# A change to a kernel

A Trainium2 kernel in raw Bass. Each change is traced through the code before it is run; then its result is given, and at the end why.

## The inputs

From the reference program:

~~~python
kernel_name = 'mk_cond_seq_d1_seqx_r4_0b3fc7'
_drawn_inputs = setup_inputs
def setup_inputs(seed: int=0):
    np.random.seed(seed)
    _w = jnp.asarray
    def _rec_inputs():
        import jax
        import jax.numpy as jnp
        _rk = jax.random.key(seed)
        x = -0.0003929 + 0.9999 * jax.random.normal(jax.random.fold_in(_rk, 1), (128, 64, 256), jnp.float32)
        _lenS = 64 - jax.random.randint(jax.random.fold_in(_rk, 7), (128,), 0, max(1, 64 // 4) + 1, jnp.int32)
        _lenS2 = 64 - jax.random.randint(jax.random.fold_in(_rk, 8), (128,), 0, max(1, 64 // 4) + 1, jnp.int32)
        cond_256 = -0.0209273 + 1.04763 * jax.random.normal(jax.random.fold_in(_rk, 11), (128, 64), jnp.float32)
        return (x, cond_256)
    x, cond_256 = _rec_inputs()
    def _L0_cond_setup():
        import jax, jax.numpy as jnp
        import numpy as np
        EPS = 1e-06
        def act_quant(x):
            scale = 127.0 / jnp.clip(jnp.max(jnp.abs(x), axis=-1, keepdims=True), 1e-05, None)
            return jnp.clip(jnp.round(x * scale), -128.0, 127.0) / scale
        def weight_quant(w):
            scale = 1.0 / jnp.clip(jnp.mean(jnp.abs(w)), 1e-05, None)
            return jnp.clip(jnp.round(w * scale), -1.0, 1.0) / scale
        key = jax.random.key(seed)
        k0, k1, k2, k3, k4 = jax.random.split(key, 5)
        B, S, D, FF, C = (4, 1024, 256, 1024, 64)
        return {'x': jax.random.normal(k0, (B, S, D), jnp.float32), 'cond': jax.random.normal(k1, (B, C), jnp.float32), 'norm_w': jax.random.normal(k2, (D, C), jnp.float32) * 0.02, 'up_w': jax.random.normal(k3, (2 * FF, D), jnp.float32) * 0.02, 'down_w': jax.random.normal(k4, (D, FF), jnp.float32) * 0.02}
    _L0_cond_all = _L0_cond_setup()
    _L0_cond_in = {k: v for k, v in _L0_cond_all.items() if k in ('norm_w', 'up_w', 'down_w')}
    del _L0_cond_all
    return {'x': x, 'cond_256': cond_256, 'L0_cond_norm_w': _L0_cond_in['norm_w'], 'L0_cond_up_w': _L0_cond_in['up_w'], 'L0_cond_down_w': _L0_cond_in['down_w']}
def setup_inputs(seed=0):
    import zlib
    import numpy as np
    out = dict(_drawn_inputs(seed))
    spreads = {}
    factors = {'cond_256': 8.0, 'L0_cond_norm_w': 8.0}
    for name, (base, spread) in spreads.items():
        noise = np.random.default_rng([zlib.crc32(name.encode()), seed]).standard_normal(out[name].shape)
        drawn = base * np.exp(spread * noise) if base else spread * noise
        out[name] = jnp.asarray(drawn.astype(out[name].dtype))
    for name, factor in factors.items():
        out[name] = (out[name] * factor).astype(out[name].dtype)
    return out
~~~

## The kernel

This version passes the check below. Parts that the changes do not touch are left out, as marked.

~~~python
import concourse.bass as bass
from concourse import mybir
from contextlib import ExitStack
def cond_bitlinear_ffn(nc: bass.Bass, x, cond_norm, up_wT, down_wT, out):
    fp32, fp16, bf16 = mybir.dt.float32, mybir.dt.float16, mybir.dt.bfloat16
    int16, int32 = mybir.dt.int16, mybir.dt.int32
    ALU, ACT, AX = mybir.AluOpType, mybir.ActivationFunctionType, mybir.AxisListType
    P = 128
    B, S, D = x.shape
    C = cond_norm.shape[0]
    FF = down_wT.shape[0]
    KD = D // P
    NF = FF // P
    NG = 4
    TOK = NG * P
    NT = B * S // TOK
    G = NT * NG
    BT = TOK // S
    SP_B = P // BT
    CW = 512
    NJ = FF // CW
    VAL, GATE = 0, 1
    AHEAD = 2
    F32G = 2
    XS, HS, QS, US, HA = 6, 3, 6, 3, 4
    DEQ = 16
    W0, W1 = 12, 62
    NP = (W1 - W0) // 2
    NPH = NJ * NP
    AS_HERE = (2, W1)
    A22, A11, A12 = 0, 1, 2
    S1, S2, S3, S4 = 0, 1, 2, 3
    EPS = 1e-6
    QMIN = 1e-5
    TINY = 1e-30
    TOP, H_ROOM = 2.0 ** 10, 2.0 ** -2
    EXP_BITS = 0x7F800000
    GRID = 2.0 ** -24
    x_tiles = x.rearrange("b s d -> (b s) d").rearrange("(t p n) d -> t p (n d)", p=P, n=NG)
    out_tiles = out.rearrange("b s d -> (b s) d").rearrange("(t p n) d -> t p (n d)", p=P, n=NG)
# ... lines 41 to 47 stand in the diff
    def paired(g):
        return W0 <= g < W1
    def hcount(g):
        return g + 1 - F32G if g < W0 else W0 - F32G + g - W1 + 1
    def hgroup(i):
        return i + F32G if i < W0 - F32G else W1 + i - (W0 - F32G)
    def unit(g, j):
        if g < F32G:
            return F32G * j + g
        return NJ * g + j if g < W0 else NJ * W0 + NJ * (g - W1) + j
    def before(u):
        return u - US + 1
    def last_early(place):
        last = NJ * W0 - 1
        return last - (last - place) % US + 1
    scale_dram = nc.dram_tensor("scale_dram", [B, D], fp32).ap()
    ctx = ExitStack()
    with ctx:
        def sb(name, shape, dt):
            return ctx.enter_context(nc.sbuf_tensor(name, shape, dt))
        def pb(name, shape, dt=fp32):
            return ctx.enter_context(nc.psum_tensor(name, shape, dt))
        def sem(name):
            return ctx.enter_context(nc.semaphore(name))
        ident = sb("ident", [P, P], fp32)
        ident_16 = sb("ident_16", [P, P], fp16)
        ones = sb("ones", [P, P], fp32)
        half_neg = sb("half_neg", [P, NG], fp32)
# ... lines 76 to 86 stand in the diff
        top = sb("top", [4, NJ], fp32)
        top_low = sb("top_low", [4, NJ], fp32)
        top_pow = sb("top_pow", [4, NJ], fp32)
        top_diag = sb("top_diag", [4, NJ, 4], fp32)
        power = sb("power", [P, 1 + 2 * NJ], fp32)
        recip = sb("recip", [P, 1 + 2 * NJ], fp32)
        comp = sb("comp", [P, NJ, 2], fp32)
        ratio = sb("ratio", [P, 2], fp32)
        least = sb("least", [P, 1], fp32)
        w_in = sb("w_in", [P, NJ, 2, KD, CW], fp32)
        w_hi = sb("w_hi", [P, NJ, 2, KD, CW], fp16)
        w_lo = sb("w_lo", [P, NJ, 2, KD, CW], fp16)
        wt_hi = sb("wt_hi", [P, NJ, 2, KD, CW], fp16)
        wt_lo = sb("wt_lo", [P, NJ, 2, KD, CW], fp16)
        wj_hi = sb("wj_hi", [P, 3, CW], fp16)
        wj_lo = sb("wj_lo", [P, 3, CW], fp16)
        dw = sb("dw", [P, NF, D], fp32)
        dw_abs = sb("dw_abs", [P, NF, D], bf16)
        dw_int = sb("dw_int", [P, NF, D], int16)
        dw_q = sb("dw_q", [P, NF, D], bf16)
        dsum = sb("dsum", [P, 1], fp32)
        dmean = sb("dmean", [P, 1], fp32)
        drec = sb("drec", [P, 1], fp32)
        dunit = sb("dunit", [P, 3], fp32)
        x_sb = sb("x_sb", [P, XS, NG, D], fp32)
        squares_out = sb("squares_out", [P, 2, NG, D], bf16)
# ... lines 113 to 116 left out
        h = sb("h", [P, 2, D], fp32)
        h_hl = sb("h_hl", [P, 2, 2, D], fp16)
# ... lines 119 to 138 left out
        y_out = sb("y_out", [P, 2, NG, D], fp32)
# ... lines 140 to 145 left out
        u_last = unit(G - 1, NJ - 1)
        last_bank = {G - 3: ps_val[unit(G - 1, 0) % US], G - 2: ps_gate[unit(G - 1, 1) % US]}
# ... lines 148 to 151 left out
        cond_loaded = sem("cond_loaded")
        w_loaded = [[sem(f"w_loaded{j}{s}") for s in range(2)] for j in range(NJ)]
# ... lines 154 to 165 left out
        pair_sum = sem("pair_sum")
        own_hi = sem("own_hi")
        own_lo = sem("own_lo")
        sums_hi = sem("sums_hi")
        sums_lo = sem("sums_lo")
        wt_sum = sem("wt_sum")
        wt_hi_ready = sem("wt_hi_ready")
        wt_ready = sem("wt_ready")
        ratio_ready = sem("ratio_ready")
        wj_ready = sem("wj_ready")
        one_ready = sem("one_ready")
        cross_ready = sem("cross_ready")
        u2_ready = sem("u2_ready")
        u3_ready = sem("u3_ready")
        gate_a_ready = sem("gate_a_ready")
        gate_b_ready = sem("gate_b_ready")
        val_a_ready = sem("val_a_ready")
        one_copied = sem("one_copied")
        cross_copied = sem("cross_copied")
        gelu_a_ready = sem("gelu_a_ready")
        gelu_b_ready = sem("gelu_b_ready")
        u2_crossed = sem("u2_crossed")
        val_b_ready = sem("val_b_ready")
# ... lines 189 to 194 stand in the diff
        lo_ready = sem("lo_ready")
        y_summed = sem("y_summed")
        setup_step = sem("setup_step")
        rep_ready = sem("rep_ready")
        scaleT_ready = sem("scaleT_ready")
        hT32_ready = sem("hT32_ready")
        scale_ready = sem("scale_ready")
        scale0_ready = sem("scale0_ready")
        wmax_ready = sem("wmax_ready")
        top_ready = sem("top_ready")
        recip_ready = sem("recip_ready")
        comp_ready = sem("comp_ready")
        wlo_ready = sem("wlo_ready")
        drec_ready = sem("drec_ready")
        dw_ready = sem("dw_ready")
        rms_s_ready = sem("rms_s_ready")
        hmul_ready = sem("hmul_ready")
        h_ready = sem("h_ready")
        tmax_ready = sem("tmax_ready")
        tclip_ready = sem("tclip_ready")
        trec_ready = sem("trec_ready")
        deq_ready = sem("deq_ready")
        q_half = sem("q_half")
        q_ready = sem("q_ready")
        ident16_ready = sem("ident16_ready")
# ... lines 220 to 244 left out
        def _(sp):
            def load_w(j, s):
                sp.dma_start(w_in[:, j, s, :, :], up_wT[:, j, s, :, :]).then_inc(w_loaded[j][s], 16)
            def load_x(t):
                if t >= XS:
                    sp.wait_ge(y_summed, NG * (t - XS + 1))
                sp.dma_start(x_sb[:, t % XS, :, :].rearrange("p n d -> p (n d)"), x_tiles[t, :, :])\
                    .then_inc(x_loaded[t % XS], 16)
            def load_scale(t):
                if t == 1:
                    sp.wait_ge(scale_stored, 16)
                if t >= 2:
                    last = NG * (t - 1) - 1
                    if paired(last):
                        sp.wait_ge(pair_mul, last - W0 + 1)
                    else:
                        sp.wait_ge(hmul_ready, hcount(last))
                rows = scale_dram[BT * t:BT * (t + 1), :].unsqueeze(1).broadcast_to([BT, SP_B, D])
                sp.dma_start(scale_tok[:, t % 2, :], rows).then_inc(scale_loaded[t % 2], 16)
            def turn_h(g):
                i = hcount(g) - 1
                sp.wait_ge(lo_ready, hcount(g))
                if i >= HS:
                    sp.wait_ge(val_ready, unit(hgroup(i - HS), NJ - 1) + 1)
                sp.dma_start_transpose(out=hT[:, i % HS, :, :, :].rearrange("p s k t -> p (s k) t"),
                                       in_=h_hl[:, g % 2, :, :].rearrange("p s d -> p (s d)"))\
                    .then_inc(hT_loaded[i % HS], 16)
            def turn_own(i):
                sp.wait_ge(own_lo, i + 1)
                if i >= 2:
                    sp.wait_ge(gate_b_ready, NJ * (i - 1))
                sp.dma_start_transpose(out=ownT[:, i % 2, :, :, :].rearrange("p s b t -> p (s b) t"),
                                       in_=own_hl[:, i % 2, :, :, :].rearrange("p s b t -> p (s b t)"))\
                    .then_inc(own_loaded[i % 2], 16)
            def turn_sums(i):
                sp.wait_ge(sums_lo, i + 1)
                if i >= 2:
                    sp.wait_ge(val_a_ready, NJ * (i - 1))
                sp.dma_start_transpose(out=sumsT[:, i % 2, :, :, :].rearrange("p s b t -> p (s b) t"),
                                       in_=sums_hl[:, i % 2, :, :, :].rearrange("p s b t -> p (s b t)"))\
                    .then_inc(sums_loaded[i % 2], 16)
            def turn_q(g):
                sp.wait_ge(q_ready, g + 1)
                if g >= QS:
                    sp.wait_ge(y_ready, g - QS + 1)
                sp.dma_start_transpose(out=qT[:, g % QS, :, :], in_=q_grid[:, g % 2, :])\
                    .then_inc(qT_loaded[g % QS], 16)
            def store(t):
# ... lines 293 to 301 stand in the diff
            load_w(1, GATE)
            load_w(1, VAL)
            load_x(1)
            sp.wait_ge(scale_ready, 1)
            sp.dma_start(scale_dram, scale_nat[:, :]).then_inc(scale_stored, 16)
            turn_h(2)
            load_scale(1)
            turn_h(3)
            sp.dma_start(dw[:, :, :], down_wT.rearrange("(f p) d -> p f d", p=P)).then_inc(dw_loaded, 16)
            load_x(2)
            def loads(g):
                t, n = g // NG, g % NG
                if n == (0 if paired(g) else 2) and t + 2 < NT:
                    load_scale(t + 2)
                if g in (4, 6, 9):
                    load_x({4: 3, 6: 4, 9: 5}[g])
                done, before = downed(g - 2) // NG, downed(g - 3) // NG
                for i in range(before, min(done, NT - 1)):
                    store(i)
                    if i + XS < NT:
                        load_x(i + XS)
            def turn_quantised(g):
                for i in range(quantised(g - 1), min(quantised(g), G - 1)):
                    turn_q(i)
# ... lines 326 to 333 left out
            for i in range(NP):
# ... lines 335 to 338 left out
                else:
                    turn_h(W1)
                    turn_h(W1 + 1)
# ... lines 342 to 346 left out
            turn_quantised(W1 - 1)
            for g in range(W1, G + 2):
                if g + AHEAD < G:
# ... lines 350 to 352 left out
            for n in range(NG):
                if n < NG - 1:
                    sp.wait_ge(y_summed, NG * (NT - 1) + n + 1)
                else:
                    sp.wait_ge(last_y, 1)
                sp.dma_start(out_tiles[NT - 1, :, n * D:(n + 1) * D], y_out[:, (NT - 1) % 2, n, :])\
                    .then_inc(y_stored[(NT - 1) % 2], 16)
            sp.wait_ge(y_stored[0], 16 * (NT // 2))
            sp.wait_ge(y_stored[1], 16 * (NT // 2 - 1 + NG))
        @block.gpsimd
        def _(pool):
# ... lines 364 to 408 left out
                                        ALU.subtract).then_inc(own_lo, 1)
            def sums_low(i):
                pool.wait_ge(sums_hi, i + 1)
                nc.gpsimd.tensor_tensor(sums_hl[:, i % 2, 1, :, :], sums[:, i % 2, :, :], sums_hl[:, i % 2, 0, :, :],
                                        ALU.subtract).then_inc(sums_lo, 1)
            def h_b(p):
                g, j = W0 + 2 * (p // NJ) + 1, p % NJ
                pool.wait_ge(val_b_ready, p + 1)
                pool.wait_ge(gelu_b_ready, p + 1)
                pool.wait_ge(q_ready, g - HA + 1)
                nc.gpsimd.tensor_tensor(act_h[:, g % HA, j, :], val_b[:, p % 2, :], gel[:, 2 + p % 2, :], ALU.mult)\
                    .then_inc(h_b_ready, 1)
            def weight_sums(j):
                pool.wait_ge(wlo_ready, 2 * j + 2)
                pool.wait_ge(whi_ready, 2 * j + 2)
                pool.wait_ge(val_ready, NJ * F32G)
                pool.wait_ge(w_first, 16)
                for s in (GATE, VAL):
                    pool.wait_ge(w_loaded[j][s], 16)
                (g0, g1), (v0, v1) = [[w_in[:, j, s, k, :] for k in range(KD)] for s in (GATE, VAL)]
                nc.gpsimd.tensor_tensor(g0, v0, g0, ALU.subtract).then_inc(wt_sum, 1)
                pool.wait_ge(wt_sum, 4 * j + 1)
                nc.gpsimd.tensor_tensor(v0, v1, v0, ALU.subtract).then_inc(wt_sum, 1)
                pool.wait_ge(wt_sum, 4 * j + 2)
                nc.gpsimd.tensor_tensor(v1, v1, g0, ALU.subtract).then_inc(wt_sum, 1)
                pool.wait_ge(wt_sum, 4 * j + 3)
                nc.gpsimd.tensor_tensor(g1, g1, v1, ALU.subtract).then_inc(wt_sum, 1)
            nc.gpsimd.memset(half_neg[:, :], -0.5).then_inc(const_ready, 1)
            nc.gpsimd.memset(eps[:, :], EPS).then_inc(const_ready, 1)
            nc.gpsimd.memset(ident[:, :], 0.0).then_inc(const_ready, 1)
            nc.gpsimd.memset(ones[:, :], 1.0).then_inc(const_ready, 1)
            pool.wait_ge(const_ready, 4)
            nc.gpsimd.affine_select(out=ident[:, :], in_=ident[:, :], compare_op=ALU.not_equal, fill=1.0,
                                    base=0, pattern=[[-1, P]], channel_multiplier=1).then_inc(const_ready, 1)
            nc.gpsimd.memset(tmax_last[:, :], QMIN).then_inc(ident16_ready, 1)
            pool.wait_ge(const_ready, 5)
            nc.gpsimd.tensor_copy(ident_16[:, :], ident[:, :]).then_inc(ident16_ready, 1)
            rms_of(0, 0, F32G)
            rms_of(0, F32G, NG)
            low_part(2)
            low_part(3)
            rms_of(1)
            def next_rms(g):
                if g % NG == 1 and g // NG + 1 < NT:
                    rms_of(g // NG + 1)
            for g in range(F32G, W0):
                if g + AHEAD < W0:
                    low_part(g + AHEAD)
                else:
                    pair_sums(g + AHEAD - W0)
                    own_low(g + AHEAD - W0)
                    sums_low(g + AHEAD - W0)
                next_rms(g)
                if g in (3, 4):
                    weight_sums(g - 3)
            rms_of(W0 // NG + 1)
            for p in range(NPH):
                i, g = p // NJ, W0 + p
                if p % NJ == 0:
                    if p:
                        h_b(p - 1)
                    if i + 2 < NP:
                        pair_sums(i + 2)
                    elif i + 2 == NP:
                        low_part(W1)
                        low_part(W1 + 1)
# ... lines 475 to 483 left out
            for g in range(W1, G - AHEAD):
                low_part(g + AHEAD)
        @block.scalar
        def _(act):
            def square(t, n):
# ... lines 489 to 494 left out
                return nc.scalar.activation(squares_out[:, t % 2, n, :], x_sb[:, t % XS, n, :], ACT.Square,
                                            scale=D ** -0.5, accum_out=msq[:, t % 2, n:n + 1])
# ... lines 497 to 502 left out
            def w_high(j):
                act.wait_ge(recip_ready, 1 + j)
                for s in (GATE, VAL):
                    col = 1 + 2 * j + (s if j == 0 else 0)
                    nc.scalar.activation(w_hi[:, j, s, :, :], w_in[:, j, s, :, :], ACT.Copy,
                                         scale=recip[:, col:col + 1]).then_inc(whi_ready, 1)
            def gelu(g, j):
                u = unit(g, j)
                if g < F32G:
                    act.wait_ge(rms_ready, 1)
                    scale = rms[:, 0, g:g + 1]
                else:
                    scale = comp[:, j, GATE:GATE + 1]
                if g == F32G:
                    act.wait_ge(comp_ready, j + 1)
                if NJ * W0 <= u < NJ * W0 + US:
                    if u % US == 2:
                        act.wait_ge(h_b_ready, NPH - 1)
                    else:
                        act.wait_ge(h_a_ready, NPH - 1 + u % US)
                elif u >= US:
                    act.wait_ge(h_ready, before(u))
                act.wait_ge(gate_ready, u + 1)
                nc.scalar.activation(gel[:, u % US, :], ps_gate[u % US][:, :], ACT.Gelu, scale=scale)\
                    .then_inc(gelu_ready, 1)
# ... lines 528 to 555 left out
                    .then_inc(gelu_a_ready, 1)
            def gelu_b(p):
                if p >= 2:
                    act.wait_ge(h_b_ready, p - 1)
                elif p == 0:
                    act.wait_ge(h_ready, last_early(2))
                act.wait_ge(gate_b_ready, p + 1)
                nc.scalar.activation(gel[:, 2 + p % 2, :], ps_grow[p % 2][:, :], ACT.Gelu, scale=comp[:, 1, GATE:GATE + 1])\
                    .then_inc(gelu_b_ready, 1)
            def quantise_here(g):
                if g == AS_HERE[0]:
                    act.wait_ge(q_ready, g)
                act.wait_ge(qT_loaded[(g - 2) % QS], 16 * ((g - 2) // QS + 1))
                act.wait_ge(trec_ready, g + 1)
                nc.scalar.activation(q_grid[:, g % 2, :], act_h[:, g % HA, :, :].rearrange("p j c -> p (j c)"), ACT.Copy,
                                     scale=trec[:, g % 2:g % 2 + 1]).then_inc(q_ready, 1)
            def weight_sum_high(j, s):
                act.wait_ge(wt_sum, 4 * (j + 1))
                act.wait_ge(recip_ready, 2)
                nc.scalar.activation(wt_hi[:, j, s, :, :], w_in[:, j, s, :, :], ACT.Copy, scale=recip[:, 3:4])\
                    .then_inc(wt_hi_ready, 1)
            def last_take():
                act.wait_ge(last_turned[0], 1)
                nc.scalar.copy(qT_last[:, 0:NF // NJ, :].rearrange("p f t -> p (f t)").bitcast(int16),
# ... lines 580 to 585 stand in the diff
            square(0, 1).then_inc(msq_ready, 1)
            square(0, 2)
            square(0, 3).then_inc(msq_ready, 1)
            gelu(0, 0)
            gelu(1, 0)
            w_high(0)
            high_part(2)
            high_part(3)
            square(1, 0)
            square(1, 1)
            gelu(0, 1)
            square(1, 2)
            square(1, 3).then_inc(msq_ready, 1)
            gelu(1, 1)
            w_high(1)
            def squares(t, n):
                if 2 <= t < NT:
                    square(t, n)
                    ins = square(t, n + 1)
                    if n == 2:
                        ins.then_inc(msq_ready, 1)
            for g in range(F32G, W0):
                if g > F32G:
                    gelu(g - 1, 1)
# ... lines 610 to 631 left out
                gelu(g, 0)
                for i in range(max(AS_HERE[0], quantised(g - 1)), quantised(g)):
                    quantise_here(i)
            gelu(W0 - 1, 1)
# ... lines 636 to 640 left out
            for p in range(NPH):
                i, g = p // NJ, W0 + p
                copy_one(p)
                copy_cross(p)
                if p:
                    gelu_b(p - 1)
                gelu_a(p)
                for n in range(quantised(g - 1), quantised(g)):
                    quantise_here(n)
                if p % NJ == 0:
                    if i + 2 < NP:
                        own_high(i + 2)
                    elif i + 2 == NP:
                        high_part(W1)
                else:
                    if i + 2 < NP:
                        sums_high(i + 2)
                    elif i + 2 == NP:
                        high_part(W1 + 1)
                if p == 0:
                    one_square(g // NG + 2, 0)
                one_square((g + 1) // NG + 2, (g + 1) % NG)
            for g in range(W1, G + 1):
                if W1 < g:
# ... lines 665 to 676 stand in the diff
            count = [0]
            def chain(ins):
                count[0] += 1
                ins.then_inc(setup_step, 1)
                dve.wait_ge(setup_step, count[0])
            def power_of_two(i, lo, hi):
                n = hi - lo
                dve.wait_ge(row_ready, i + 1)
                chain(nc.vector.tensor_reduce(top[0:n, i:i + 1], ps_chain[0:n, 0:P], AX.X, ALU.max))
                chain(nc.vector.tensor_scalar(top_low[0:n, i:i + 1], top[0:n, i:i + 1], TINY, 1.0 / TOP, ALU.max, ALU.mult))
                chain(nc.vector.tensor_scalar(top_pow[0:n, i:i + 1].bitcast(int32), top_low[0:n, i:i + 1].bitcast(int32),
                                              EXP_BITS, None, ALU.bitwise_and))
                nc.vector.tensor_scalar(top_diag[0:n, i, 0:n], ident[0:n, 0:n], top_pow[0:n, i:i + 1], None, ALU.mult)\
                    .then_inc(top_ready, 1)
            def take_power(i, lo, hi):
                dve.wait_ge(spread_ready, i + 1)
                nc.vector.reciprocal(recip[:, lo:hi], ps_chain[:, P:P + hi - lo]).then_inc(recip_ready, 1)
                chain(nc.vector.tensor_copy(power[:, lo:hi], ps_chain[:, P:P + hi - lo]))
            def weight_comp(j):
                lo = 1 + 2 * j
                both = power[:, lo:lo + 2] if j == 0 else power[:, lo:lo + 1].broadcast_to([P, 2])
                nc.vector.tensor_scalar(comp[:, j, :], both, power[:, 0:1], 1.0 / H_ROOM, ALU.mult, ALU.mult)\
                    .then_inc(comp_ready, 1)
            def joint_weights():
# ... lines 701 to 710 left out
            def weight_sum_low(j, s):
                dve.wait_ge(wt_hi_ready, 2 * j + (1 if s == GATE else 2))
                nc.vector.scalar_tensor_tensor(wt_lo[:, j, s, :, :], w_in[:, j, s, :, :], recip[:, 3:4],
                                               wt_hi[:, j, s, :, :], ALU.mult, ALU.subtract).then_inc(wt_ready, 1)
            def first_scale():
                dve.wait_ge(scaleT_summed, 1)
                nc.vector.tensor_scalar(scaleT[:, :, :].rearrange("p k b -> p (k b)"), ps_scaleT[:, 0:KD * BT], 1.0, None,
                                        ALU.add).then_inc(scaleT_ready, 1)
                dve.wait_ge(scaleT_ready, 1)
            def take_xT(g):
                dve.wait_ge(xT_turned, g + 1)
                nc.vector.tensor_tensor(hT32[:, g, :, :].rearrange("p k (b s) -> p (k b) s", s=SP_B),
                                        ps_xT[g][:, 0:D].rearrange("p (c s) -> p c s", s=SP_B),
                                        scaleT[:, :, :].rearrange("p k b -> p (k b)").unsqueeze(2)
                                        .broadcast_to([P, KD * BT, SP_B]), ALU.mult).then_inc(hT32_ready, 1)
            def scale_max():
                dve.wait_ge(nat_summed, 1)
                nc.vector.tensor_scalar(scale_nat[:, :], ps_nat[:, 0:D], 1.0, None, ALU.add).then_inc(scale_ready, 1)
# ... lines 729 to 731 left out
            def scale_first_tile():
                dve.wait_ge(rep_summed, 1)
                nc.vector.tensor_scalar(scale_tok[:, 0, :], ps_rep[:, 0:D], 1.0, None, ALU.add)\
                    .then_inc(scale0_ready, 1)
            def weight_max(j, s):
                col = 1 + 2 * j + s
                if j == 0 and s == GATE:
                    dve.wait_ge(w_first, 16)
                dve.wait_ge(w_loaded[j][s], 16)
                nc.vector.tensor_reduce(maxima[:, col:col + 1], w_in[:, j, s, :, :], AX.XY, ALU.max,
                                        apply_absolute_value=True).then_inc(wmax_ready, 1)
                if j == 1 and s == VAL:
                    dve.wait_ge(wmax_ready, 5)
                    nc.vector.tensor_reduce(maxima[:, 5:6], maxima[:, 1:5], AX.X, ALU.max).then_inc(wmax_ready, 1)
            def weight_low(j, s):
                col = 1 + 2 * j + (s if j == 0 else 0)
                dve.wait_ge(whi_ready, 2 * j + (1 if s == GATE else 2))
                nc.vector.scalar_tensor_tensor(w_lo[:, j, s, :, :], w_in[:, j, s, :, :], recip[:, col:col + 1],
# ... lines 750 to 810 left out
            def token_scale(g):
                i = g % 2
                if paired(g):
                    dve.wait_ge((h_a_ready, h_b_ready)[(g - W0) % 2], NJ * ((g - W0) // 2 + 1))
                else:
                    dve.wait_ge(h_ready, unit(g, NJ - 1) + 1)
                nc.vector.tensor_reduce(tmax[:, i:i + 1], act_h[:, g % HA, :, :], AX.XY, ALU.max,
                                        apply_absolute_value=True).then_inc(tmax_ready, 1)
                dve.wait_ge(tmax_ready, g + 1)
                low = least[:, 0:1] if paired(g) else QMIN / (127.0 * GRID)
                nc.vector.tensor_scalar(tclip[:, i:i + 1], tmax[:, i:i + 1], 1.0 / (127.0 * GRID), low, ALU.mult, ALU.max)\
                    .then_inc(tclip_ready, 1)
                if AS_HERE[0] <= g - 2 < AS_HERE[1]:
                    dve.wait_ge(q_ready, g - 1)
                dve.wait_ge(tclip_ready, g + 1)
                nc.vector.reciprocal(trec[:, i:i + 1], tclip[:, i:i + 1]).then_inc(trec_ready, 1)
            def dequant_scale(g):
                if g >= DEQ:
                    dve.wait_ge(y_summed, g - DEQ + 1)
                n = 2 if g == G - 1 else 1 if paired(g) else 0
                nc.vector.tensor_scalar(deq[:, g % DEQ:g % DEQ + 1], tclip[:, g % 2:g % 2 + 1], dunit[:, n:n + 1], None,
                                        ALU.mult).then_inc(deq_ready, 1)
# ... lines 833 to 841 left out
            def quantise_last():
                g = G - 1
# ... lines 844 to 847 left out
            def sum_y(g):
# ... lines 849 to 853 left out
                nc.vector.scalar_tensor_tensor(y_out[:, t % 2, n, :], y_bank(g)[:, 0:D], deq[:, g % DEQ:g % DEQ + 1],
                                               x_sb[:, t % XS, n, :], ALU.mult, ALU.add).then_inc(y_summed, 1)
            def sum_downed(g):
                for i in range(downed(g - 2), min(downed(g - 1), G - 1)):
                    sum_y(i)
            def last_part(lo, hi, i):
                u = unit(G - 1, NJ - 1)
                dve.wait_ge(gelu_ready, u + 1)
                dve.wait_ge(last_half, i + 1)
                nc.vector.scalar_tensor_tensor(act_h[:, (G - 1) % HA, NJ - 1, lo:hi], ps_val[(u + i) % US][:, 0:hi - lo],
# ... lines 864 to 866 left out
                nc.vector.tensor_reduce(tmax_last[:, 1 + i:2 + i], act_h[:, (G - 1) % HA, NJ - 1, lo:hi], AX.X, ALU.max,
                                        apply_absolute_value=True).then_inc(last_max, 1)
            def last_group():
                g, i = G - 1, (G - 1) % 2
                dve.wait_ge(ident16_ready, 1)
                dve.wait_ge(h_ready, unit(G - 1, 0) + 1)
# ... lines 873 to 878 left out
                dve.wait_ge(tclip_ready, g + 1)
                nc.vector.reciprocal(trec[:, i:i + 1], tclip[:, i:i + 1]).then_inc(trec_ready, 1)
                quantise_last()
                dequant_scale(g)
                sum_y(g - 4)
                dve.wait_ge(last_turned[1], 1)
                nc.vector.tensor_copy(qT_last[:, NF // NJ:NF, :].rearrange("p f t -> p (f t)").bitcast(int16),
                                      ps_gate[(u_last + 2) % US][:, :].bitcast(int16)[:, 0:CW]).then_inc(last_qT[1], 1)
                sum_y(g - 3)
                sum_y(g - 2)
                sum_y(g - 1)
                dve.wait_ge(deq_ready, g + 1)
                dve.wait_ge(y_ready, g + 1)
                nc.vector.scalar_tensor_tensor(y_out[:, (NT - 1) % 2, NG - 1, :], ps_y[g % 2][:, 0:D],
                                               deq[:, g % DEQ:g % DEQ + 1], x_sb[:, (NT - 1) % XS, NG - 1, :],
                                               ALU.mult, ALU.add).then_inc(last_y, 1)
            def down_weight_mean():
                dve.wait_ge(dtotal_ready, 1)
                chain(nc.vector.tensor_scalar(dmean[:, :], ps_y[1][:, 0:1], 1.0 / (D * FF), QMIN, ALU.mult, ALU.max))
                nc.vector.reciprocal(drec[:, :], dmean[:, :]).then_inc(drec_ready, 1)
                nc.vector.tensor_copy(dunit[:, 0:1], dmean[:, :])
                nc.vector.tensor_scalar(dunit[:, 1:2], dmean[:, :], comp[:, 1, GATE:GATE + 1], None, ALU.mult)
                chain(nc.vector.tensor_scalar(dunit[:, 2:3], dmean[:, :], 1.0 / (127.0 * GRID), None, ALU.mult))
            def ternary_down_weights():
                dve.wait_ge(dwint_ready, 1)
# ... lines 904 to 911 stand in the diff
            take_xT(0)
            take_xT(1)
            scale_max()
            weight_max(0, GATE)
# ... lines 916 to 921 stand in the diff
            scale_h(2)
# ... lines 923 to 929 stand in the diff
            weight_low(0, VAL)
            take_power(1, 3, 4)
            combine(1, 0)
            weight_comp(1)
            dve.wait_ge(recip_ready, 2)
# ... lines 935 to 942 stand in the diff
                    if not AS_HERE[0] <= i < AS_HERE[1]:
                        quantise(i)
            for g in range(F32G, W0):
                if g + AHEAD < W0:
                    scale_h(g + AHEAD)
                else:
                    scale_h(2 * (g + AHEAD) - W0)
                    scale_h(2 * (g + AHEAD) - W0 + 1)
                combine(g - 1, 1)
                if g == 4:
                    down_weight_mean()
                    dequant_scale(0)
                quantise_step(g)
                sum_downed(g)
                combine(g, 0)
                if g == 5:
                    ternary_down_weights()
                    weight_sum_low(0, GATE)
                if g == 6:
                    weight_sum_low(0, VAL)
                if g == 7:
                    joint_weights()
                if g in (9, 10):
                    weight_sum_low(1, (GATE, VAL)[g - 9])
            combine(W0 - 1, 1)
            for p in range(NPH):
                i, g = p // NJ, W0 + p
                if p:
                    h_a(p - 1)
                for n in range(quantised(g - 1), quantised(g)):
                    token_scale(n)
                    dequant_scale(n)
                u2_cross(p)
                sum_downed(g)
                if p % NJ == 0:
                    if i + 2 < NP:
                        scale_h(g + 4)
                        scale_h(g + 5)
                    elif i + 2 == NP:
                        scale_h(W1)
                        scale_h(W1 + 1)
                u3_cross(p)
            h_a(NPH - 1)
            for g in range(W1, G):
# ... lines 987 to 995 stand in the diff
        def _(pe):
            def keep_awake(n):
                for _ in range(n):
                    nc.tensor.matmul(ps_awake[:, 0:CW // 2], awake[:, 0:P], awake[:, :], start=True, stop=True)
            def first_scale():
                for k in range(KD):
                    ins = nc.tensor.matmul(ps_scaleT[:, k * BT:(k + 1) * BT], norm_sb[:, k * P:(k + 1) * P],
                                           cond_sb[:, 0:BT], start=True, stop=True)
                ins.then_inc(scaleT_summed, 1)
            def turn_x(g):
                pe.wait_ge(x_first[g], 16)
                for k in range(KD):
                    ins = nc.tensor.transpose(ps_xT[g][:, k * P:(k + 1) * P], x_sb[:, 0, g, k * P:(k + 1) * P], ident[:, :])
                ins.then_inc(xT_turned, 1)
            def rows(i, lo, hi, ready):
                pe.wait_ge(wmax_ready, ready)
                if i >= 1:
                    pe.wait_ge(recip_ready, i)
                nc.tensor.transpose(ps_chain[0:hi - lo, 0:P], maxima[:, lo:hi], ident[:, :]).then_inc(row_ready, 1)
            def spread(i, lo, hi):
                pe.wait_ge(top_ready, i + 1)
                n = hi - lo
                nc.tensor.matmul(ps_chain[:, P:P + n], ones[0:n, :], top_diag[0:n, i, 0:n], start=True, stop=True)\
                    .then_inc(spread_ready, 1)
            def project_f32(bank, g, j, s):
                for k in range(KD):
                    if g == 0:
                        pe.wait_ge(w_first if j == 0 and s == GATE and k == 0 else w_loaded[j][s], 16)
                    ins = nc.tensor.matmul(bank[:, :], hT32[:, g, k, :], w_in[:, j, s, k, :], start=(k == 0),
# ... lines 1025 to 1085 left out
            def half(g, j, s):
                u = unit(g, j)
                if NJ * W0 <= u < NJ * W0 + US:
                    n = u % US
                    if s == GATE:
                        pe.wait_ge(*((gelu_b_ready, NPH - 1 + n) if n < 2 else (gelu_a_ready, NPH - 1)))
                    else:
                        pe.wait_ge(*((h_a_ready, NPH - 1 + n) if n < 2 else (gelu_a_ready, NPH)))
                elif u >= US:
                    pe.wait_ge(gelu_ready if s == GATE else h_ready, before(u))
                if g < F32G:
                    if j == 0 and s == GATE:
                        pe.wait_ge(hT32_ready, g + 1)
                else:
                    if g == F32G:
                        pe.wait_ge(whi_ready, 2 * j + (1 if s == GATE else 2))
                    if j == 0 and s == GATE:
                        i = hcount(g) - 1
                        pe.wait_ge(hT_loaded[i % HS], 16 * (i // HS + 1))
                into = project_f32 if g < F32G else project
                if s == GATE:
                    into(ps_gate[u % US], g, j, s).then_inc(gate_ready, 1)
                else:
                    into(ps_val[u % US], g, j, s).then_inc(val_ready, 1)
            def last_val():
                g, j = G - 1, NJ - 1
# ... lines 1112 to 1122 left out
            def last_turn():
                pe.wait_ge(ident16_ready, 2)
                pe.wait_ge(gelu_ready, unit(G - 1, NJ - 1) + 1)
# ... lines 1126 to 1132 left out
            def last_down():
                g = G - 1
                pe.wait_ge(y_summed, G - 4)
                for f in range(NF):
                    if f % (NF // NJ) == 0:
                        pe.wait_ge(last_qT[f // (NF // NJ)], 1)
                    ins = nc.tensor.matmul(ps_y[g % 2][:, 0:D], qT_last[:, f, :], dw_q[:, f, :], start=(f == 0),
                                           stop=(f == NF - 1))
                ins.then_inc(y_ready, 1)
            def down(g):
                if g == 0:
                    pe.wait_ge(dw_ready, 1)
                if g == G - 3:
                    pe.wait_ge(h_ready, unit(G - 1, 0) + 1)
                elif g == G - 2:
                    pe.wait_ge(gelu_ready, unit(G - 1, 1) + 1)
                elif g >= 2:
                    pe.wait_ge(y_summed, g - 1)
                pe.wait_ge(qT_loaded[g % QS], 16 * (g // QS + 1))
                for f in range(NF):
                    ins = nc.tensor.matmul(y_bank(g)[:, 0:D], qT[:, g % QS, f, :], dw_q[:, f, :], start=(f == 0),
                                           stop=(f == NF - 1))
                ins.then_inc(y_ready, 1)
            pe.wait_ge(awake_ready, 1)
# ... lines 1157 to 1179 stand in the diff
            half(1, 1, GATE)
            spread(1, 5, 6)
            half(1, 1, VAL)
            def downs(g):
                for i in range(downed(g - 1), min(downed(g), G - 1)):
                    if i == G - 2:
                        last_turn()
                    down(i)
            def step(g):
                for j in range(NJ):
                    half(g, j, GATE)
                    if g == W1 and j == 0:
                        product_four(NPH - 1)
                    if g < G - 1 or j < NJ - 1:
                        half(g, j, VAL)
                    else:
                        last_val()
            for g in range(F32G, W0):
                step(g)
                if g == 3:
                    pe.wait_ge(dsum_ready, 1)
                    nc.tensor.matmul(ps_y[1][:, 0:1], ones[:, :], dsum[:, :], start=True, stop=True)\
                        .then_inc(dtotal_ready, 1)
# ... lines 1203 to 1205 left out
            for g in range(W1, G):
                step(g)
                downs(g)
            downs(G)
# ... lines 1210 to 1214 left out
def kernel(x, cond_256, L0_cond_norm_w, L0_cond_up_w, L0_cond_down_w):
# ... lines 1216 to 1220 left out
    laid_out = {
        "x": _np.ascontiguousarray(x),
        "cond_norm": _np.ascontiguousarray(_np.concatenate([_np.asarray(cond_256).T, _np.asarray(L0_cond_norm_w).T], 1)),
        "up_wT": chunks_first(_np.ascontiguousarray(L0_cond_up_w)),
# ... lines 1225 to 1232 left out
~~~

## The check

Each version is built for the chip and then run in the instruction-level simulator with its race detector on. The run must end, and the outputs must be finite and agree with the reference within bounds. A version can fail by a data race, a semaphore race, a deadlock, NaN or inf, wrong values, a read of memory that it has not written, or a refusal by the build. The simulator fills memory that was never written with NaN and refuses most reads of bytes that still belong to an earlier tile.

## Change 1, to the kernel above

~~~diff
--- before.py
+++ after.py
@@ -41,7 +41,7 @@
     def quantised(g):
         if g < 8:
             return max(0, g - 2)
-        return min(G, g - 1 if g < W1 else g)
+        return min(G, g - 1 if g <= W1 else g)
     def downed(g):
         behind = 5 if g < 10 else 4 if g < W1 else 3 if g < G else 0
         return max(0, min(G, g - behind))
@@ -76,11 +76,11 @@
         eps = sb("eps", [P, NG], fp32)
         awake = sb("awake", [P, CW // 2], bf16)
         table = sb("table", [P, 1], fp32)
-        cn_sb = sb("cn_sb", [C, B + D], fp32)
+        cn_sb = sb("cn_sb", [P, B + D], fp32)
         cond_sb, norm_sb = cn_sb[:, 0:B], cn_sb[:, B:B + D]
         scaleT = sb("scaleT", [P, KD, BT], fp32)
         hT32 = sb("hT32", [P, F32G, KD, P], fp32)
-        cond_rep = sb("cond_rep", [C, BT, SP_B], fp32)
+        cond_rep = sb("cond_rep", [P, BT, SP_B], fp32)
         scale_nat = sb("scale_nat", [P, D], fp32)
         scale_tok = sb("scale_tok", [P, 2, D], fp32)
         maxima = sb("maxima", [P, 2 + 2 * NJ], fp32)
@@ -189,6 +189,7 @@
         h_a_ready = sem("h_a_ready")
         h_b_ready = sem("h_b_ready")
         awake_ready = sem("awake_ready")
+        cn_padded = sem("cn_padded")
         const_ready = sem("const_ready")
         rms_step = sem("rms_step")
         rms_ready = sem("rms_ready")
@@ -293,9 +294,8 @@
                 sp.wait_ge(y_summed, NG * (t + 1))
                 sp.dma_start(out_tiles[t, :, :], y_out[:, t % 2, :, :].rearrange("p n d -> p (n d)"))\
                     .then_inc(y_stored[t % 2], 16)
-            sp.dma_start(cn_sb[:, :], cond_norm).then_inc(cond_loaded, 16)
+            sp.dma_start(cn_sb[0:C, :], cond_norm).then_inc(cond_loaded, 16)
             sp.dma_start(w_in[:, 0, GATE, 0, :], up_wT[:, 0, GATE, 0, :]).then_inc(w_first, 16)
-            sp.dma_start(w_in[:, 0, GATE, 1, :], up_wT[:, 0, GATE, 1, :]).then_inc(w_loaded[0][GATE], 16)
             load_w(0, VAL)
             sp.dma_start(x_sb[:, 0, F32G:NG, :].rearrange("p n d -> p (n d)"), x_tiles[0, :, F32G * D:NG * D])\
                 .then_inc(x_loaded[0], 16)
@@ -580,6 +580,8 @@
                                ps_gate[(u_last + 1) % US][:, :].bitcast(int16)[:, 0:CW]).then_inc(last_qT[0], 1)
             for n in range(F32G):
                 nc.scalar.dma_start(x_sb[:, 0, n, :], x_tiles[0, :, n * D:(n + 1) * D]).then_inc(x_first[n], 16)
+                if n == 0:
+                    nc.scalar.dma_start(w_in[:, 0, GATE, 1, :], up_wT[:, 0, GATE, 1, :]).then_inc(w_loaded[0][GATE], 16)
             act.wait_ge(const_ready, 1)
             nc.scalar.activation(table[:, :], half_neg[:, 0:1], ACT.Gelu).then_inc(table_ready, 1)
             square(0, 0)
@@ -665,12 +667,13 @@
                     gelu(g - 1, 1)
                 if g + AHEAD < G:
                     high_part(g + AHEAD)
-                if g < G:
+                if g == W1:
                     gelu(g, 0)
-                if g == W1:
                     gelu_b(NPH - 1)
                 for i in range(quantised(g - 1), min(quantised(g), AS_HERE[1])):
                     quantise_here(i)
+                if W1 < g < G:
+                    gelu(g, 0)
             last_take()
         @block.vector
         def _(dve):
@@ -904,8 +907,10 @@
                 nc.vector.tensor_scalar(dw_q[:, :, :], dw_int[:, :, :], 1.0, -1.0, ALU.min, ALU.max)\
                     .then_inc(dw_ready, 1)
             nc.vector.memset(awake[:, :], 1.0).then_inc(awake_ready, 1)
+            nc.vector.memset(cn_sb[C:P, :], 0.0).then_inc(cn_padded, 1)
+            dve.wait_ge(cn_padded, 1)
             dve.wait_ge(cond_loaded, 16)
-            nc.vector.tensor_copy(cond_rep[:, :, :], cond_sb[:, 0:BT].unsqueeze(2).broadcast_to([C, BT, SP_B]))\
+            nc.vector.tensor_copy(cond_rep[:, :, :], cond_sb[:, 0:BT].unsqueeze(2).broadcast_to([P, BT, SP_B]))\
                 .then_inc(rep_ready, 1)
             dve.wait_ge(const_ready, 5)
             first_scale()
@@ -916,6 +921,7 @@
             scale_first_tile()
             weight_max(0, VAL)
             power_of_two(0, 0, 3)
+            weight_max(1, GATE)
             take_power(0, 0, 3)
             dve.wait_ge(recip_ready, 1)
             scale_rms()
@@ -923,7 +929,6 @@
             weight_comp(0)
             scale_h(3)
             combine(0, 0)
-            weight_max(1, GATE)
             weight_max(1, VAL)
             weight_low(0, GATE)
             power_of_two(1, 5, 6)
@@ -935,8 +940,8 @@
             weight_low(1, GATE)
             combine(0, 1)
             weight_low(1, VAL)
-            def quantise_step(g):
-                for i in range(quantised(g - 1), quantised(g)):
+            def quantise_step(g, skip=0):
+                for i in range(quantised(g - 1) + skip, quantised(g)):
                     token_scale(i)
                     if g >= 4:
                         dequant_scale(i)
@@ -987,9 +992,11 @@
                 if g + AHEAD < G:
                     scale_h(g + AHEAD)
                 if g > W1:
+                    token_scale(W1 - 1)
+                    dequant_scale(W1 - 1)
                     combine(g - 1, 1)
                 sum_downed(g)
-                quantise_step(g)
+                quantise_step(g, g - W1)
                 combine(g, 0)
             last_group()
         @block.tensor
@@ -1157,23 +1164,23 @@
             keep_awake(10)
             pe.wait_ge(const_ready, 5)
             turn_x(0)
-            keep_awake(4)
+            keep_awake(5)
+            pe.wait_ge(cn_padded, 1)
             pe.wait_ge(cond_loaded, 16)
             first_scale()
-            keep_awake(1)
             turn_x(1)
             pe.wait_ge(rep_ready, 1)
             nc.tensor.matmul(ps_rep[:, 0:D], cond_rep[:, :, :].rearrange("c b s -> c (b s)"), norm_sb,
                              start=True, stop=True).then_inc(rep_summed, 1)
             nc.tensor.matmul(ps_nat[:, 0:D], cond_sb, norm_sb, start=True, stop=True).then_inc(nat_summed, 1)
             half(0, 0, GATE)
+            half(1, 0, GATE)
             half(0, 0, VAL)
             pe.wait_ge(scale_ready, 1)
             rows(0, 0, 3, 3)
-            half(1, 0, GATE)
-            spread(0, 0, 3)
             pe.wait_ge(scale0_ready, 1)
             half(1, 0, VAL)
+            spread(0, 0, 3)
             half(0, 1, GATE)
             half(0, 1, VAL)
             rows(1, 5, 6, 6)
~~~

### Trace

1. Hunks in order.
 - `quantised`: `g < W1` becomes `g <= W1`.
 - `cn_sb`, `cond_rep`: C partitions become P.
 - New semaphore `cn_padded`.
 - SP: the cond load goes to `cn_sb[0:C]`; the `w_in[:,0,GATE,1]` load leaves the queue.
 - ACT: that load is issued after `x_first[0]`'s.
 - ACT tail: for g > W1, `gelu(g,0)` follows `quantise_here`.
 - DVE: memset of `cn_sb[C:P]`, two waits, wider `cond_rep` copy.
 - DVE: `weight_max(1,GATE)` moves ahead of `take_power(0)`.
 - DVE tail: `quantise_step` gets `skip`; group 61's scale moves to g=63.
 - PE: padding wait, `keep_awake` counts, `half(1,0,GATE)` earlier, `spread(0)` later.

2. Constants. D=256, B·S=8192, TOK=512, so NT=16 and G=64. BT=8, SP_B=16, C=64, NJ=2, NP=25, NPH=50, W0=12, W1=62, US=3, QS=6, HA=4. `quantised`: 61→60, 62→61 (was 62), 63→63, 64→64.

3. Padding. The matmuls now contract over 128 rows. Rows 0..63 come from the DMA (`cond_loaded` 16), rows 64..127 from `memset(cn_sb[C:P, :], 0.0)`, which starts at partition 64. The writes are disjoint. Could NaN from unwritten rows enter? PE holds `pe.wait_ge(cn_padded, 1)` and `cond_loaded` before `first_scale()`. The copy to `cond_rep` follows `dve.wait_ge(cn_padded, 1)` and writes all 128 rows; `ps_rep`'s matmul waits `rep_ready`. Zero rows times zero rows add nothing, and `ps_nat` has both operands from the same buffer. Bytes per partition are unchanged: a smaller-partition tensor already reserved them on all 128.

4. Moved weight load. Only one DMA increments `w_loaded[0][GATE]`, still by 16. `project_f32` for g=0 waits `w_first` at k=0, then `w_loaded[0][GATE]` at k=1; `weight_max(0,GATE)` waits both. Those full-count waits hold whichever queue issues the DMA.

5. PE start. New order: half(0,0,GATE), half(1,0,GATE), half(0,0,VAL), rows, half(1,0,VAL), spread. Units: unit(0,0)=0, unit(1,0)=1. Gate increments stay in order 0,1 and val increments 0,1, so `gelu(0,0)` at 1 and `gelu(1,0)` at 2 mean what they did. half(1,0,GATE) waits `hT32_ready` 2. DVE supplies that from `take_xT(1)`, needing `xT_turned` 2 from `turn_x(1)`, earlier on PE. It reads `w_in[:,0,GATE]`, whose loads half(0,0,GATE) already awaited.

6. Does half(1,0,GATE) overwrite a bank in use? It now stands before `pe.wait_ge(scale_ready, 1)`, and writes `ps_gate[1]`. If `ps_nat` were in that bank, `scale_max`'s read would race with it, since `hT32_ready` 2 precedes `scale_max` on DVE. The bank layout is in left-out lines. Three gate banks, three val banks and two y banks fill eight, so the early tensors do alias some. The printed waits show that `hT32_ready` covers `ps_xT` and `ps_scaleT`, and `scale0_ready` covers `ps_rep` for what follows it. The location of `ps_nat` cannot be fixed from what is printed. This stays an open risk, not a fault.

7. rows and spread. `rows(0,0,3,3)` needs `wmax_ready` 3: from `scale_max` (an unseen increment), then weight_max(0,GATE) and (0,VAL). The moved weight_max(1,GATE) is fourth, as before, writing column 3, which rows(0) does not read. `wait_ge(wmax_ready, 5)` still sees all. It waits on `load_w(1, GATE)`, issued by SP before `wait_ge(scale_ready, 1)`. spread(0) waits `top_ready` 1 from `power_of_two(0)`, which needs only `row_ready` 1. half(1,0,VAL) in between waits for `scale0_ready`, whose producer stands earlier on DVE. No cycle.

8. Tail, ACT by hand.
 - g=62: gelu(62,0), gelu_b(49), quantise_here(60).
 - g=63: gelu(62,1), then range(61, min(63,62)) gives 61, then gelu(63,0).
 - g=64: gelu(63,1), range(63,62) empty, last_take.

 Group 61 is covered once.

9. Tail, DVE.
 - g=62: sum 56, `quantise_step(62,0)` = 60, combine(62,0).
 - g=63: token_scale(61), dequant(61), combine(62,1), sums 57 and 58, `quantise_step(63,1)` = range(62,63), combine(63,0).

 Counts `tmax_ready`, `trec_ready`, `deq_ready` still rise 61, 62, 63 in order. token_scale(61) waits `h_b_ready` 50; Pool's h_b(49) needs gelu_b(49), ahead of quantise_here(60) on ACT, and `q_ready` 58.

10. Cycle in the tail? quantise_here(61) waits `trec_ready` 62, issued on DVE before combine(62,1) and needing `q_ready` 60. token_scale(62) waits `q_ready` 61, from quantise_here(60), whose `trec_ready` 61 came at g=62. combine(63,0) needs gelu(63,0), behind quantise_here(61), already satisfiable. PE: down(57), down(58) want `y_summed` 56, 57, supplied by g ≤ 62; down(60) wants 59, supplied by the g=63 sums. Nothing circular.

11. Transposes. The g loop of SP is partly unseen, but with `turn_quantised(g)` in it: 60 at 62, 61 and 62 at 63. turn_q(61) wants `y_ready` 56, turn_q(62) 57, both early.

12. WAR on `trec[1]`: group 63's reciprocal overwrites what quantise_here(61) reads. combine(63,0) consumes gelu(63,0), now placed after quantise_here(61) on strict-FIFO ACT, and precedes last_group.

13. `q_ready` has two incrementers at the hand-over 61 (ACT) to 62 (DVE). Formerly gelu(62,1) came after quantise_here(61) and combine(62,1) gave an indirect order. Now gelu(62,1) comes before it. Does DVE's quantise(62) wait for `q_ready` 62? Its body is left out. The opposite hand-over has an explicit `if g == AS_HERE[0]: act.wait_ge(q_ready, g)`. Without a counterpart turn_q(61) could be met by the wrong increment. No printed line shows it missing.

14. Weighing. No printed line gives a fault. The riskiest changed order that printed lines decide is that of the `trec[1]` rewrite, kept behind `quantise_here(61)` by the `gelu_ready` waits on DVE. Two items rest on unseen lines: the bank of `ps_nat`, and quantise(62)'s wait. The forecast is a pass, with a data race or semaphore race as the remaining risks.

Verdict before the run: it passes the check (chance of passing: 77 in 100).

### Result

The version passed the check. It also gave the right result on a Trainium2 chip.

## Why change 1 passed

A near version failed with a data race:

~~~text
RaceCondition: Serialization hazard (Pool instruction with Q7 core 4 writing SBUF partitions 64-79 then Pool instruction with Q7 core 0 writing SBUF partitions 64-79): the earlier instruction is Pool instruction #13 and engine Pool is only synchronized with Pool instructions through #11 when the current instruction issues; two Q7 cores both reading, or both writing, the same 16 SBUF partitions at the same time can corrupt data and hang the Pool engine (seen on trn2 hardware). Make the Pool engine wait for the earlier instruction's completion before it issues the current one.
Earlier instruction:
[cut]
~~~

From that version to this one:

~~~diff
--- before.py
+++ after.py
@@ -434,5 +434,4 @@
                 pool.wait_ge(wt_sum, 4 * j + 3)
                 nc.gpsimd.tensor_tensor(g1, g1, v1, ALU.subtract).then_inc(wt_sum, 1)
-            nc.gpsimd.memset(awake[:, :], 1.0).then_inc(awake_ready, 1)
             nc.gpsimd.memset(half_neg[:, :], -0.5).then_inc(const_ready, 1)
             nc.gpsimd.memset(eps[:, :], EPS).then_inc(const_ready, 1)
@@ -445,5 +444,4 @@
             pool.wait_ge(const_ready, 5)
             nc.gpsimd.tensor_copy(ident_16[:, :], ident[:, :]).then_inc(ident16_ready, 1)
-            nc.gpsimd.memset(cn_sb[C:P, :], 0.0).then_inc(cn_padded, 1)
             rms_of(0, 0, F32G)
             rms_of(0, F32G, NG)
@@ -909,4 +907,6 @@
                 nc.vector.tensor_scalar(dw_q[:, :, :], dw_int[:, :, :], 1.0, -1.0, ALU.min, ALU.max)\
                     .then_inc(dw_ready, 1)
+            nc.vector.memset(awake[:, :], 1.0).then_inc(awake_ready, 1)
+            nc.vector.memset(cn_sb[C:P, :], 0.0).then_inc(cn_padded, 1)
             dve.wait_ge(cn_padded, 1)
             dve.wait_ge(cond_loaded, 16)
~~~

The place most easily broken is the new padding write. `cn_sb[C:P, :]` starts at partition 64, and the passing version issues it with `nc.vector.memset`.

The near version issued it with `nc.gpsimd.memset`, directly after the `ident_16` copy. The rule comes from the message: two Pool instructions whose different Q7 cores write the same 16 partitions need a completion wait between them. Cores count from the operand's start partition. A write starting at 0 gives partitions 64-79 to core 4; a write starting at 64 gives them to core 0. The different buffers do not matter.

Pool waited for `const_ready` 5, which covers the `affine_select`. It waited on neither the `tmax_last` memset nor the `ident_16` copy, both of which increment `ident16_ready`. The message names instruction #13, synchronised through #11; the pair is likely the `ident_16` copy and the padding memset.

On the Vector engine no Q7 cores are involved. The readers stay ordered: `dve.wait_ge(cn_padded, 1)` stands before the `cond_rep` copy, and `pe.wait_ge(cn_padded, 1)` before `first_scale()`.

The Trainium skill also says that consecutive Pool instructions are no barrier between cores, though its example is a read after a write. The passing version also gave the right result on a chip.

The trace in hindsight. Step 3 decided most: it noted the start at partition 64, the disjoint rows and the waits on both readers. It did not ask what the issuing engine changes, which is where the near version broke.

Two slips. Step 7 says that `weight_max(1, GATE)` writes column 3. With `VAL, GATE = 0, 1` and `col = 1 + 2 * j + s` it writes column 4, which `rows(0, 0, 3, 3)` does not read either, so that step's conclusion stands. The other is in step 1: "two waits". The diff adds one Vector wait, `dve.wait_ge(cn_padded, 1)`; the wait on `cond_loaded` already stood there. The tail counts in steps 8 to 12 recount correctly.

Steps 6, 7, 11 and 13 rested partly on left-out lines; step 6's total of eight banks is inferred from indexing. The pass under the race detector settles for the simulator the `ps_nat` bank doubt of step 6 and the `q_ready` hand-over of step 13, though which unseen line closes each is not shown.

To carry over. When a change adds a Pool write that starts at a partition other than 0, map its Q7 cores from that start and check for a completion wait or an explicit drain between it and other Pool instructions whose different cores write the same 16 partitions, even in other buffers.
